# Part 3: the order of the uses of the shared PSUM bank, with the waits and engine steps that follow it

A Trainium2 kernel in raw Bass, reviewed for correctness before it was run.

## The reference

~~~python
import numpy as np
import jax
import jax.numpy as jnp
def _softmax(x, axis=-1):
    return jax.nn.softmax(x, axis=axis)
def _gelu(x):
    return jax.nn.gelu(x, approximate=True)
def _silu(x):
    return jax.nn.silu(x)
def _sigmoid(x):
    return jax.nn.sigmoid(x)
def _layernorm(x, axis=-1, eps=1e-05):
    m = jnp.mean(x, axis=axis, keepdims=True)
    v = jnp.var(x, axis=axis, keepdims=True)
    return (x - m) / jnp.sqrt(v + eps)
def _scatter_add(tgt, idx, src, axis=0):
    return tgt.at[idx].add(src)
def _segment_sum(src, seg, n):
    return jax.ops.segment_sum(src, seg, n)
kernel_name = 'mk_xattn_ffn_d2_seqx_r4_7c2863'
def setup_inputs(seed: int=0):
    np.random.seed(seed)
    _w = jnp.asarray
    def _rec_inputs():
        import jax
        import jax.numpy as jnp
        _rk = jax.random.key(seed)
        x = -0.0003929 + 0.9999 * jax.random.normal(jax.random.fold_in(_rk, 1), (8, 256, 256), jnp.float32)
        _lenS = 256 - jax.random.randint(jax.random.fold_in(_rk, 7), (8,), 0, max(1, 256 // 4) + 1, jnp.int32)
        _lenS2 = 256 - jax.random.randint(jax.random.fold_in(_rk, 8), (8,), 0, max(1, 256 // 4) + 1, jnp.int32)
        _ctx_768P = jax.random.normal(jax.random.fold_in(_rk, 11), (8, 16, 192), jnp.float32)
        _ctx_768c = jax.random.dirichlet(jax.random.fold_in(_rk, 511), 0.3 * jnp.ones((16,), jnp.float32), (8, 256))
        _ctx_768t = jnp.einsum('bsk,bkd->bsd', _ctx_768c, _ctx_768P)
        _ctx_768t = _ctx_768t * jax.lax.rsqrt(jnp.mean(jnp.square(_ctx_768t)) + 1e-12) * 0.953939
        ctx_768 = 0.00095986 + 0.999812 * (_ctx_768t + 0.3 * jax.random.normal(jax.random.fold_in(_rk, 611), (8, 256, 192), jnp.float32))
        _validS = jnp.arange(256)[None, :] < _lenS[:, None]
        _validS2 = jnp.arange(256)[None, :] < _lenS2[:, None]
        _causal = jnp.tril(jnp.ones((256, 256), dtype=bool))
        mask_BxS2_bf1 = jnp.ones((8, 256), dtype=bool)
        return (x, ctx_768, mask_BxS2_bf1)
    x, ctx_768, mask_BxS2_bf1 = _rec_inputs()
    def _L0_xattn_setup():
        import jax, jax.numpy as jnp
        import numpy as np
        DIM = 256
        CTX_DIM = 192
        HEADS = 16
        key = jax.random.key(seed)
        ks = jax.random.split(key, 7)
        B, N, M = (4, 1024, 64)
        x = jax.random.normal(ks[0], (B, N, DIM), dtype=jnp.float32)
        context = jax.random.normal(ks[1], (B, M, CTX_DIM), dtype=jnp.float32)
        context_mask = jnp.ones((B, M), dtype=bool)
        s_d = 1.0 / np.sqrt(DIM)
        s_c = 1.0 / np.sqrt(CTX_DIM)
        Wq = jax.random.normal(ks[2], (DIM, DIM), dtype=jnp.float32) * s_d
        Wk = jax.random.normal(ks[3], (CTX_DIM, DIM), dtype=jnp.float32) * s_c
        Wv = jax.random.normal(ks[4], (CTX_DIM, DIM), dtype=jnp.float32) * s_c
        Wo = jax.random.normal(ks[5], (DIM, DIM), dtype=jnp.float32) * s_d
        return {'x': x, 'context': context, 'context_mask': context_mask, 'Wq': Wq, 'Wk': Wk, 'Wv': Wv, 'Wo': Wo}
    _L0_xattn_all = _L0_xattn_setup()
    _L0_xattn_in = {k: v for k, v in _L0_xattn_all.items() if k in ('Wq', 'Wk', 'Wv', 'Wo')}
    del _L0_xattn_all
    def _L0_ffn_setup():
        import jax, jax.numpy as jnp
        import numpy as np
        B, SEQ, DIM = (2, 1024, 256)
        E, S = (8, 128)
        HID = 4 * DIM
        SCALE = DIM ** 0.5
        def rmsnorm(x, gamma):
            n = jnp.linalg.norm(x, axis=-1, keepdims=True)
            return x / jnp.maximum(n, 1e-12) * SCALE * gamma
        key = jax.random.key(seed)
        ks = jax.random.split(key, 4)
        w_init = lambda k, shape: jax.random.normal(k, shape, dtype=jnp.float32) * 0.02
        return {'x': jax.random.normal(ks[0], (B, SEQ, DIM), dtype=jnp.float32), 'norm_gamma': jnp.ones((DIM,), jnp.float32), 'slot_norm_gamma': jnp.ones((DIM,), jnp.float32), 'slot_embeds': jax.random.normal(ks[1], (E, S, DIM), dtype=jnp.float32), 'w1': w_init(ks[2], (E, DIM, HID)), 'b1': jnp.zeros((E, HID), jnp.float32), 'w2': w_init(ks[3], (E, HID, DIM)), 'b2': jnp.zeros((E, DIM), jnp.float32)}
    _L0_ffn_all = _L0_ffn_setup()
    _L0_ffn_in = {k: v for k, v in _L0_ffn_all.items() if k in ('norm_gamma', 'slot_norm_gamma', 'slot_embeds', 'w1', 'b1', 'w2', 'b2')}
    del _L0_ffn_all
    def _L1_xattn_setup():
        import jax, jax.numpy as jnp
        import numpy as np
        N_HEADS = 16
        D_HEAD = 64
        key = jax.random.key(seed)
        ks = jax.random.split(key, 7)
        B, SQ, SKV = (2, 512, 512)
        D_MODEL, D_COND, D_ATTN = (256, 192, N_HEADS * D_HEAD)
        return {'x': jax.random.normal(ks[0], (B, SQ, D_MODEL), jnp.float32), 'cond': jax.random.normal(ks[1], (B, SKV, D_COND), jnp.float32), 'w_q': jax.random.normal(ks[2], (D_MODEL, D_ATTN), jnp.float32) * D_MODEL ** (-0.5), 'w_k': jax.random.normal(ks[3], (D_COND, D_ATTN), jnp.float32) * D_COND ** (-0.5), 'w_v': jax.random.normal(ks[4], (D_COND, D_ATTN), jnp.float32) * D_COND ** (-0.5), 'w_out': jax.random.normal(ks[5], (D_ATTN, D_MODEL), jnp.float32) * D_ATTN ** (-0.5), 'b_out': jnp.zeros((D_MODEL,), jnp.float32)}
    _L1_xattn_all = _L1_xattn_setup()
    _L1_xattn_in = {k: v for k, v in _L1_xattn_all.items() if k in ('w_q', 'w_k', 'w_v', 'w_out', 'b_out')}
    del _L1_xattn_all
    def _L1_ffn_setup():
        import jax, jax.numpy as jnp
        import numpy as np
        DIM = 256
        def _reference_tuple_inner(x, W_r, W_k, W_v, mu_r, mu_k):
            B, T, C = x.shape
            x_prev = jnp.concatenate([jnp.zeros((B, 1, C), x.dtype), x[:, :-1, :]], axis=1)
            xr = mu_r * x + (1.0 - mu_r) * x_prev
            xk = mu_k * x + (1.0 - mu_k) * x_prev
            r = jax.nn.sigmoid(jnp.einsum('btc,dc->btd', xr, W_r))
            k = jnp.einsum('btc,dc->btd', xk, W_k)
            k_act = jnp.square(jax.nn.relu(k))
            out = r * jnp.einsum('btc,dc->btd', k_act, W_v)
            new_state = x[:, -1, :]
            return (out, new_state)
        key = jax.random.key(seed)
        ks = jax.random.split(key, 6)
        B, T, C = (8, 512, DIM)
        x = jax.random.normal(ks[0], (B, T, C), dtype=jnp.float32)
        s = 1.0 / np.sqrt(C)
        W_r = jax.random.uniform(ks[1], (C, C), jnp.float32, -s, s)
        W_k = jax.random.uniform(ks[2], (C, C), jnp.float32, -s, s)
        W_v = jax.random.uniform(ks[3], (C, C), jnp.float32, -s, s)
        mu_r = jax.random.uniform(ks[4], (C,), jnp.float32)
        mu_k = jax.random.uniform(ks[5], (C,), jnp.float32)
        return {'x': x, 'W_r': W_r, 'W_k': W_k, 'W_v': W_v, 'mu_r': mu_r, 'mu_k': mu_k}
    _L1_ffn_all = _L1_ffn_setup()
    _L1_ffn_in = {k: v for k, v in _L1_ffn_all.items() if k in ('W_r', 'W_k', 'W_v', 'mu_r', 'mu_k')}
    del _L1_ffn_all
    return {'x': x, 'ctx_768': ctx_768, 'mask_BxS2_bf1': mask_BxS2_bf1, 'L0_xattn_Wq': _L0_xattn_in['Wq'], 'L0_xattn_Wk': _L0_xattn_in['Wk'], 'L0_xattn_Wv': _L0_xattn_in['Wv'], 'L0_xattn_Wo': _L0_xattn_in['Wo'], 'L0_ffn_norm_gamma': _L0_ffn_in['norm_gamma'], 'L0_ffn_slot_norm_gamma': _L0_ffn_in['slot_norm_gamma'], 'L0_ffn_slot_embeds': _L0_ffn_in['slot_embeds'], 'L0_ffn_w1': _L0_ffn_in['w1'], 'L0_ffn_b1': _L0_ffn_in['b1'], 'L0_ffn_w2': _L0_ffn_in['w2'], 'L0_ffn_b2': _L0_ffn_in['b2'], 'L1_xattn_w_q': _L1_xattn_in['w_q'], 'L1_xattn_w_k': _L1_xattn_in['w_k'], 'L1_xattn_w_v': _L1_xattn_in['w_v'], 'L1_xattn_w_out': _L1_xattn_in['w_out'], 'L1_xattn_b_out': _L1_xattn_in['b_out'], 'L1_ffn_W_r': _L1_ffn_in['W_r'], 'L1_ffn_W_k': _L1_ffn_in['W_k'], 'L1_ffn_W_v': _L1_ffn_in['W_v'], 'L1_ffn_mu_r': _L1_ffn_in['mu_r'], 'L1_ffn_mu_k': _L1_ffn_in['mu_k']}
def reference(x, ctx_768, mask_BxS2_bf1, L0_xattn_Wq, L0_xattn_Wk, L0_xattn_Wv, L0_xattn_Wo, L0_ffn_norm_gamma, L0_ffn_slot_norm_gamma, L0_ffn_slot_embeds, L0_ffn_w1, L0_ffn_b1, L0_ffn_w2, L0_ffn_b2, L1_xattn_w_q, L1_xattn_w_k, L1_xattn_w_v, L1_xattn_w_out, L1_xattn_b_out, L1_ffn_W_r, L1_ffn_W_k, L1_ffn_W_v, L1_ffn_mu_r, L1_ffn_mu_k):
    import jax
    import jax.numpy as jnp
    def _L0_xattn_ref(x, context, context_mask, Wq, Wk, Wv, Wo):
        import jax, jax.numpy as jnp
        import numpy as np
        DIM = 256
        CTX_DIM = 192
        HEADS = 16
        B, N, _ = x.shape
        M = context.shape[1]
        hd = DIM // HEADS
        scale = hd ** (-0.5)
        q = (x @ Wq).reshape(B, N, HEADS, hd).transpose(0, 2, 1, 3)
        k = (context @ Wk).reshape(B, M, HEADS, hd).transpose(0, 2, 1, 3)
        v = (context @ Wv).reshape(B, M, HEADS, hd).transpose(0, 2, 1, 3)
        scores = jnp.einsum('bhid,bhjd->bhij', q, k) * scale
        max_neg = -jnp.finfo(scores.dtype).max
        scores = jnp.where(context_mask[:, None, None, :], scores, max_neg)
        attn = jax.nn.softmax(scores, axis=-1)
        out = jnp.einsum('bhij,bhjd->bhid', attn, v)
        out = out.transpose(0, 2, 1, 3).reshape(B, N, DIM)
        return out @ Wo
    def _L0_ffn_ref(x, norm_gamma, slot_norm_gamma, slot_embeds, w1, b1, w2, b2):
        import jax, jax.numpy as jnp
        import numpy as np
        B, SEQ, DIM = (2, 1024, 256)
        E, S = (8, 128)
        HID = 4 * DIM
        SCALE = DIM ** 0.5
        def rmsnorm(x, gamma):
            n = jnp.linalg.norm(x, axis=-1, keepdims=True)
            return x / jnp.maximum(n, 1e-12) * SCALE * gamma
        xn = rmsnorm(x, norm_gamma)
        sn = rmsnorm(slot_embeds, slot_norm_gamma)
        logits = jnp.einsum('bnd,esd->bnes', xn, sn)
        dispatch = jax.nn.softmax(logits, axis=1)
        b, n, e, s = logits.shape
        combine = jax.nn.softmax(logits.reshape(b, n, e * s), axis=-1)
        slots = jnp.einsum('bnd,bnes->besd', xn, dispatch)
        h = jnp.einsum('besd,edh->besh', slots, w1) + b1[None, :, None, :]
        h = jax.nn.gelu(h, approximate=False)
        eo = jnp.einsum('besh,ehd->besd', h, w2) + b2[None, :, None, :]
        eo = eo.reshape(b, e * s, DIM)
        out = jnp.einsum('bmd,bnm->bnd', eo, combine)
        return out
    def _L1_xattn_ref(x, cond, w_q, w_k, w_v, w_out, b_out):
        import jax, jax.numpy as jnp
        import numpy as np
        N_HEADS = 16
        D_HEAD = 64
        B, SQ, _ = x.shape
        SKV = cond.shape[1]
        scale = D_HEAD ** (-0.5)
        q = (x @ w_q).reshape(B, SQ, N_HEADS, D_HEAD)
        k = (cond @ w_k).reshape(B, SKV, N_HEADS, D_HEAD)
        v = (cond @ w_v).reshape(B, SKV, N_HEADS, D_HEAD)
        attn = jnp.einsum('bqhd,bkhd->bhqk', q, k) * scale
        attn = jax.nn.softmax(attn, axis=-1)
        out = jnp.einsum('bhqk,bkhd->bqhd', attn, v).reshape(B, SQ, N_HEADS * D_HEAD)
        return out @ w_out + b_out
    def _L1_ffn_ref(x, W_r, W_k, W_v, mu_r, mu_k):
        import jax, jax.numpy as jnp
        import numpy as np
        DIM = 256
        def _reference_tuple_inner(x, W_r, W_k, W_v, mu_r, mu_k):
            B, T, C = x.shape
            x_prev = jnp.concatenate([jnp.zeros((B, 1, C), x.dtype), x[:, :-1, :]], axis=1)
            xr = mu_r * x + (1.0 - mu_r) * x_prev
            xk = mu_k * x + (1.0 - mu_k) * x_prev
            r = jax.nn.sigmoid(jnp.einsum('btc,dc->btd', xr, W_r))
            k = jnp.einsum('btc,dc->btd', xk, W_k)
            k_act = jnp.square(jax.nn.relu(k))
            out = r * jnp.einsum('btc,dc->btd', k_act, W_v)
            new_state = x[:, -1, :]
            return (out, new_state)
        return _reference_tuple_inner(x, W_r, W_k, W_v, mu_r, mu_k)[0]
    x = x + _L0_xattn_ref(_layernorm(x, axis=-1), ctx_768, mask_BxS2_bf1, L0_xattn_Wq, L0_xattn_Wk, L0_xattn_Wv, L0_xattn_Wo)
    x = x + _L0_ffn_ref(_layernorm(x, axis=-1), L0_ffn_norm_gamma, L0_ffn_slot_norm_gamma, L0_ffn_slot_embeds, L0_ffn_w1, L0_ffn_b1, L0_ffn_w2, L0_ffn_b2)
    x = x + _L1_xattn_ref(_layernorm(x, axis=-1), ctx_768, L1_xattn_w_q, L1_xattn_w_k, L1_xattn_w_v, L1_xattn_w_out, L1_xattn_b_out)
    x = x + _L1_ffn_ref(_layernorm(x, axis=-1), L1_ffn_W_r, L1_ffn_W_k, L1_ffn_W_v, L1_ffn_mu_r, L1_ffn_mu_k)
    return x
_drawn_inputs = setup_inputs
def setup_inputs(seed=0):
    import zlib
    import numpy as np
    out = dict(_drawn_inputs(seed))
    spreads = {'L0_ffn_norm_gamma': (1.0, 0.2),
     'L0_ffn_slot_norm_gamma': (1.0, 0.2),
     'L0_ffn_b1': (0.0, 0.277),
     'L0_ffn_b2': (0.0, 0.1),
     'L1_xattn_b_out': (0.0, 0.1)}
    factors = {'L1_ffn_W_r': 3.291, 'L1_ffn_mu_r': 8.0}
    for name, (base, spread) in spreads.items():
        noise = np.random.default_rng([zlib.crc32(name.encode()), seed]).standard_normal(out[name].shape)
        drawn = base * np.exp(spread * noise) if base else spread * noise
        out[name] = jnp.asarray(drawn.astype(out[name].dtype))
    for name, factor in factors.items():
        out[name] = (out[name] * factor).astype(out[name].dtype)
    return out
~~~

## The kernel before

This version passed the check below.

Parts that the change does not touch are left out, as marked.

~~~python
from contextlib import ExitStack
import concourse.bass as bass
from concourse import mybir
F32 = mybir.dt.float32
F32R = mybir.dt.float32r
U8 = mybir.dt.uint8
I32 = mybir.dt.int32
ALU = mybir.AluOpType
ACT = mybir.ActivationFunctionType
AX = mybir.AxisListType
P = 128
MASKED = 2.0 ** 100
LN_EPS = 1e-5
EXP_MAX = 80.0
RMS_FLOOR = 1e-24
ROOT_GUESS = float(0x5F375A00)
LN_STEPS = 14
RMS_STEPS = 15
def terms(a_hi, a_lo, b_hi, b_lo):
    return ((a_hi, b_hi), (a_lo, b_hi), (a_hi, b_lo))
def halves(bank):
    return bank.rearrange("p (a n) -> p a n", a=2)
# ... lines 23 to 31 left out
class Buffers:
    def __init__(self, sb, sem, i, KC, N, D):
        NT, DT = N // P, D // P
# ... lines 35 to 61 left out
        self.sum_taken = sem(f"sum_taken{i}")
        self.g_ready = sem(f"g_ready{i}")
        self.g_hi = sem(f"g_hi{i}")
        self.g_lo = sem(f"g_lo{i}")
        self.ctx_hi_made = sem(f"ctx_hi_made{i}")
        self.ctx_lo_made = sem(f"ctx_lo_made{i}")
# ... lines 68 to 70 left out
def xattn_ffn_kernel(nc, a, out):
    B, N, D = a["x"].shape
    C = a["ctxT"].shape[1]
    KC = C // 2
    H = 16
# ... lines 76 to 78 left out
    E, S, _ = a["slots"].shape
    HID = a["w1"].shape[2]
    NT = N // P
    DT = D // P
    G = 4
    GH = H // G
    RH = 2 * HD0
    MOVES = 4 * GH + 1
    VW = P + 32
    M = E * S
    PAIRS = E // 2
    HT = HID // P
    HP = H // 2
    BH = B // 2
    assert N == 256 and D == 256 and S == P and HD0 == 16 and HD1 == 64 and B == 8 and HT == 8
    x1_dram = nc.dram_tensor("x1_dram", (B, P, NT, D), F32, kind="Internal").ap()
    slots_dram = nc.dram_tensor("slots_dram", (E, P, DT, B, S), F32, kind="Internal").ap()
    comb_dram = nc.dram_tensor("comb_dram", (B, P, E, N), F32, kind="Internal").ap()
    eo_dram = nc.dram_tensor("eo_dram", (E, P, B, D), F32, kind="Internal").ap()
    with ExitStack() as ctx:
        place = ExitStack()
        def sb(name, shape, dt):
            return place.enter_context(nc.sbuf_tensor(name, shape, dt))
        def sem(name):
            return ctx.enter_context(nc.semaphore(name))
        ps_s = ctx.enter_context(nc.psum_tensor("ps_s", [P, 2, 512], F32))
        ps_t = ctx.enter_context(nc.psum_tensor("ps_t", [P, 2, 512], F32))
        ps_o = ctx.enter_context(nc.psum_tensor("ps_o", [P, 2, 512], F32))
        ps_yg = ctx.enter_context(nc.psum_tensor("ps_yg", [P, 2, 512], F32))
        ps_y = ps_yg[:, 0, :]
        ps_g = ps_yg[:, 1, :]
        ident = ctx.enter_context(nc.sbuf_tensor("ident", [P, P], F32))
# ... lines 111 to 140 left out
        with ExitStack() as sub:
            raw0 = sub.enter_context(nc.sbuf_tensor("raw0", [P, 3584], F32))
            slot_raw = sub.enter_context(nc.sbuf_tensor("slot_raw", [P, E, D], F32))
# ... lines 144 to 148 left out
        def both(name, shape, dt):
            return ctx.enter_context(nc.sbuf_tensor(name, shape, dt))
# ... lines 151 to 265 left out
        SPLIT_STEPS = (0, 1, 3, 4)
        HU = 2 * HT
        NSPLIT = 10
# ... lines 269 to 376 left out
        def turns(engine, turn):
# ... lines 378 to 382 left out
            turn(B, (-1,))
        def base_of(uses, b):
            def count(i, off):
                return sum((1, u[2], u[3])[i] for u in uses.values() if u[1] == off)
# ... lines 387 to 395 left out
            return base
        def use_of(uses, b, has, key):
            if key not in uses or uses[key][1] not in has:
                return None
            before = [u for k, u in uses.items() if k < key and u[1] in has]
            number, by_act, by_dve = base_of(uses, b)
            return (uses[key][0], uses[key][1], number + len(before), by_act + sum(u[2] for u in before),
                    by_dve + sum(u[3] for u in before))
        RAW = {"wq0": slice(0, 1024), "wk0": slice(1024, 2048), "wv0": slice(2048, 2560), "wo0": slice(2560, 3584)}
        SEQ1 = [("head", h) for h in range(12)] + [("slots", j) for j in range(PAIRS)] + \
               [("head", h) for h in range(12, H)]
        USES1 = {0: ("q1", 0, 1, 1), 1: ("k1", 0, 1, 1), 3: ("v1", 0, 1, 1), 5: ("xT", 1, 1, 1), 7: ("q0", 1, 1, 1),
                 8: ("rT", -1, 1, 1), 9: ("logit0", -1, 1, 0), 10: ("logit1", -1, 1, 0), 11: ("logit2", -1, 1, 0),
                 12: ("logit3", -1, 1, 0), 13: ("k0", 1, 1, 1), 14: ("v0", 1, 1, 1), 16: ("comb0", -1, 1, 0),
                 17: ("comb1", -1, 1, 0), 18: ("comb2", -1, 1, 0), 19: ("comb3", -1, 1, 0)}
        def unit1(b, n):
# ... lines 412 to 419 left out
        def use1(b, has, n):
            use = use_of(USES1, b, has, n)
            return use and (use[0], use[1], use[2], use[4])
        def part1_pe(pe):
# ... lines 424 to 438 left out
            def use_g(b, has, n):
# ... lines 440 to 442 left out
                name, off, i, s = use
                pe.wait_ge(w.g_hi, since(i))
                pe.wait_ge(w.g_lo, since(s))
                kind, k = name[:-1], name[-1]
                if name == "xT":
                    pe.wait_ge(w.xn_made, b + off + 1)
                    last = pe_transposes(w.xn, ps_g)
# ... lines 450 to 477 left out
                else:
                    pe.wait_ge(comb_ready, (b + off) * NT + NT)
                    for i2 in range(2):
                        for t in range(NT):
                            m = (2 * int(k) + i2) * P
                            last = nc.tensor.transpose(halves(ps_g)[:, i2, t * P:t * P + P],
                                                       comb[:, t, m:m + P], ident[:, :])
                last.then_inc(w.g_ready, 1)
            def scores(b, has, n):
                kind, k, u = unit1(b, n)
# ... lines 488 to 495 left out
                else:
                    pe.wait_ge(w.g_hi, use1(b, has, 10 if k < PAIRS // 2 else 12)[2] + 1)
                    for i in range(2):
                        for t in range(NT):
# ... lines 500 to 502 left out
            def product(b, has, n):
# ... lines 504 to 507 left out
                if kind == "head":
# ... lines 509 to 516 left out
                    if k == 0:
                        pe.wait_ge(w.g_lo, base_of(USES1, b)[2])
                    if k == 2 * GH:
                        pe.wait_ge(w.g_lo, use1(b, has, 3)[3] + 1)
                    col = (k % GH) * P
                    for t in range(NT):
# ... lines 523 to 562 left out
        def part1_act(act):
# ... lines 564 to 569 left out
            def copy_g(b, has, n):
# ... lines 571 to 573 left out
                name, off, i, s = use
                act.wait_ge(w.g_ready, i + 1)
                kind, k = name[:-1], name[-1]
                if name == "xT":
                    nc.scalar.activation(w.xT_hi[:, :, :], halves(ps_g), ACT.Copy).then_inc(w.g_hi, 1)
                elif name == "rT":
                    nc.scalar.activation(rT_hi[:, :, :], halves(ps_g), ACT.Copy).then_inc(w.g_hi, 1)
                elif kind == "q":
                    act.wait_ge(w.g_lo, since(s))
                    nc.scalar.activation(q_full[:, :, :], halves(ps_g), ACT.Copy).then_inc(w.g_hi, 1)
                elif kind == "k":
                    j = int(k)
                    act.wait_ge(qk_moved[j], (b + off) * MOVES * 16)
                    nc.scalar.activation(k_hi[:, 2 * j:2 * j + 2, :], halves(ps_g), ACT.Copy).then_inc(w.g_hi, 1)
                elif kind == "v":
                    j = int(k)
                    act.wait_ge(w.pv_done, since(units_of_half(b, j)))
                    vv = v_pad[:, :, 2 * j:2 * j + 2, :].rearrange("p t g (j w) -> p t (g j) w", w=VW)
                    for t in range(NT):
                        last = nc.scalar.activation(vv[:, t, :, 0:HD0],
                                                    ps_g[:, t * P:t * P + P].rearrange("p (j d) -> p j d", d=HD0),
                                                    ACT.Copy)
                    last.then_inc(w.g_hi, 1)
                elif kind == "logit":
                    t, half = int(k) % 2, int(k) // 2
                    act.wait_ge(cexp_ready, (b + off) * NT)
                    act.wait_ge(w.scores_ready, b * NU1 - PAIRS)
                    nc.scalar.activation(logit[:, t, half * 512:half * 512 + 512], ps_g, ACT.Copy).then_inc(w.g_hi, 1)
                else:
                    act.wait_ge(comb_stored, (b + off) * 16)
                    nc.scalar.activation(combT[:, 2 * int(k):2 * int(k) + 2, :], halves(ps_g),
                                         ACT.Copy).then_inc(w.g_hi, 1)
            def store_slots(b, j):
                act.wait_ge(slot_copied, b * PAIRS + j + 1)
# ... lines 608 to 610 left out
            def turn(b, has):
                for n in range(NU1):
# ... lines 613 to 622 left out
                    if n == 5 and 1 in has:
                        act.wait_ge(w.ctx_loaded, b * 16 + 32)
                        if 0 in has:
                            act.wait_ge(w.g_ready, use1(b, has, 3)[2] + 1)
                        nc.scalar.activation(w.ctxT_hi[:, :, :], w.ctxT[:, :, :], ACT.Copy).then_inc(w.ctx_hi_made, 1)
                    if n == 9 and -1 in has:
# ... lines 629 to 631 left out
                    if n in (13, 14) and -1 in has:
                        t = n - 13
                        act.wait_ge(cmax_ready, (b - 1) * NT + t + 1)
                        act.wait_ge(cinv_ready, (b - 1) * NT)
                        act.wait_ge(w.g_ready, use1(b, has, 9)[2])
                        nc.scalar.activation(comb[:, t, :], logit[:, t, :], ACT.Exp, bias=comb_stat[:, 0, t:t + 1],
                                             accum_out=comb_stat[:, 1, t:t + 1]).then_inc(cexp_ready, 1)
# ... lines 639 to 642 left out
                if -1 in has:
                    store_slots(b, 2)
                    store_slots(b, 3)
                    act.wait_ge(w.g_hi, use1(b, has, 19)[2] + 1)
                    act.dma_start(comb_dram[b - 1, :, :, :], combT[:, :, :]).then_inc(comb_stored, 16)
            def copy_heads(b, g):
# ... lines 649 to 662 left out
        def part1_dve(dve):
# ... lines 664 to 702 left out
            def copy_g(b, has, n):
# ... lines 704 to 706 left out
                name, off, i, s = use
                dve.wait_ge(w.g_hi, i + 1)
                kind, k = name[:-1], name[-1]
                if name == "xT":
                    dve_lo(w.xT_lo[:, :, :], halves(ps_g), w.xT_hi[:, :, :]).then_inc(w.g_lo, 1)
                elif name == "rT":
                    dve_lo(rT_lo[:, :, :], halves(ps_g), rT_hi[:, :, :]).then_inc(w.g_lo, 1)
                elif kind == "q":
                    j = int(k)
                    dve.wait_ge(qk_moved[j], (b + off) * MOVES * 16)
                    qf = q_full[:, :, :].rearrange("p a n -> p (a n)").bitcast(F32)
                    nc.vector.scalar_tensor_tensor(q_mix[:, 2 * j:2 * j + 2, :].rearrange("p a n -> p (a n)"), qf,
                                                   lo_rows[:, 0:1], ps_g, ALU.mult, ALU.add).then_inc(w.g_lo, 1)
                elif kind == "k":
                    j = int(k)
                    dve_lo(k_lo[:, 2 * j:2 * j + 2, :], halves(ps_g), k_hi[:, 2 * j:2 * j + 2, :]).then_inc(w.g_lo, 1)
                else:
                    j = int(k)
                    vv = v_pad[:, :, 2 * j:2 * j + 2, :].rearrange("p t g (j w) -> p t (g j) w", w=VW)
                    for t in range(NT):
                        last = dve_lo(vv[:, t, :, HD0:2 * HD0],
                                      ps_g[:, t * P:t * P + P].rearrange("p (j d) -> p j d", d=HD0), vv[:, t, :, 0:HD0])
                    last.then_inc(w.g_lo, 1)
            def copy_heads(b, g):
                dve.wait_ge(w.oT_hi_ready, b * G + g + 1)
# ... lines 732 to 736 left out
            def turn(b, has):
                for n in range(NU1):
# ... lines 739 to 756 left out
                    if n == 4 and 1 in has:
                        if 0 in has:
                            dve.wait_ge(w.g_lo, use1(b, has, 0)[3])
                        dve_normed(x_norm, w.x_in, w.xn).then_inc(w.xn_made, 1)
                    if n == 5 and -1 in has:
# ... lines 762 to 783 left out
                    if n in (12, 13) and -1 in has:
                        t = n - 12
                        dve.wait_ge(w.g_hi, use1(b, has, 11 + t)[2] + 1)
                        nc.vector.tensor_reduce(comb_stat[:, 0, t:t + 1], logit[:, t, :], AX.X, ALU.max,
                                                negate=True).then_inc(cmax_ready, 1)
# ... lines 789 to 801 left out
        def part1_pool(pool):
# ... lines 803 to 813 left out
            def turn(b, has):
                for n in range(NU1):
# ... lines 816 to 821 left out
                    if n == 7 and -1 in has:
                        pool.wait_ge(xc_made, b)
                        pool.wait_ge(xr_lo_made, b - 1)
                        pool.wait_ge(w.g_ready, base_of(USES1, b)[0])
                        nc.gpsimd.tensor_tensor(xr[:, :, :], xc[:, :, :],
                                                gamma[:, :].unsqueeze(1).to_broadcast([P, NT, D]),
# ... lines 828 to 833 left out
        def part1_sp(sp):
# ... lines 835 to 845 left out
            def move_half(b, batch, has, j):
                sp.wait_ge(w.g_lo, use1(b, has, 13 if j == 0 else 1)[3] + 1)
                sp.sem_inc(sp_passed, 1)
                sp.wait_ge(w.scores_ready, since(units_of_half(b, j)))
# ... lines 850 to 895 left out
        PIECES = split_pieces()
# ... lines 897 to 929 left out
        EARLY = {12: 0, 13: 1, 14: 2}
# ... lines 931 to 1065 left out
            load(0)
            sp.dma_start(b1_sb[:, :, :], a["b1"].rearrange("e p h -> p e h")).then_inc(b_loaded, 16)
            sp.dma_start(b2_sb[:, :, :].rearrange("p e d -> p (e d)"),
                         a["b2"].rearrange("e d -> (e d)").partition_broadcast(P)).then_inc(b_loaded, 16)
            sp_weight(sp, 0)
            sp_weight(sp, 1)
            def expert(e, own, following):
                if not isinstance(e, int) or e > 0:
                    store(e - 1, 1)
                if following:
                    load(e + 1)
                if own and not following:
                    for i in range(2, len(W3)):
                        sp_weight(sp, i)
                if own:
                    store(e, 0)
            experts(sp, expert)
            sp.wait_ge(eo_stored[0], 16 * E)
            sp.wait_ge(eo_stored[1], 16 * E)
        USES3 = {(2 * p - 4, 1): (f"pair{p}", 0, 1, 1) for p in range(2, HP)} | {
            (1, 1): ("experts0", 1, 0, 1), (3, 1): ("v2", 0, 1, 1), (5, 1): ("experts1", 1, 0, 1),
            (7, 1): ("shift", -1, 1, 0), (9, 1): ("v3", 0, 1, 1), (11, 0): ("xT", 1, 1, 1),
            (11, 1): ("mix_k", -1, 1, 0), (12, 0): ("mix_r", -1, 0, 1), (12, 1): ("pair0", 1, 1, 1),
            (13, 1): ("v0", 1, 1, 1), (14, 0): ("mix_v", -1, 0, 1), (14, 1): ("pair1", 1, 1, 1),
            (15, 0): ("v1", 1, 1, 1)}
        def unit3(b, n):
            if isinstance(b, int) and ((b <= 0 and n < 0) or b < 0 or (b == B and n >= 0)):
                return None
            return b * H + n
        def pair_of(n):
            return ((n - 6) // 2, 0) if n >= 6 else ((n + H - 6) // 2, -1)
        def has_pair(b, off):
            return not isinstance(b, int) or 0 <= b + off < B
        def part3_pe(pe):
            w = u3
            pe.wait_ge(w3_lo, 2 * len(W3))
            pe.wait_ge(tables_made, 3)
            def use_g(b, has, key):
                use = use_of(USES3, b, has, key)
                if use is None:
                    return
                name, off, _, by_act, by_dve = use
                pe.wait_ge(w.g_hi, by_act)
                pe.wait_ge(w.g_lo, by_dve)
                nb = b + off
                if name[:7] == "experts":
# ... lines 1112 to 1129 left out
                elif name[:4] == "pair":
# ... lines 1131 to 1133 left out
                    for i, (wt, hi, lo) in enumerate(((wq1, w.xT_hi, w.xT_lo), (wk1, w.ctxT_hi, w.ctxT_lo))):
                        prods = [x for c in range(2) for x in terms(wt[:, 0, c, cols], wt[:, 1, c, cols],
                                                                    hi[:, c, :], lo[:, c, :])]
                        for k, (l, r) in enumerate(prods):
                            last = nc.tensor.matmul(halves(ps_g)[:, i, :], l, r, start=k == 0, stop=k == 5)
                elif name == "xT":
                    pe.wait_ge(w.xn_made, nb + 1)
                    last = pe_transposes(w.xn, ps_g)
                elif name == "shift":
                    pe.wait_ge(x3n_made, nb + 1)
                    last = pe_transposes(x3n, ps_g)
                elif name == "mix_k":
                    pe.wait_ge(mix_lo_made, nb + 1)
                    for m in range(DT):
                        mm = slice(m * P, m * P + P)
                        prods = [x for c in range(DT) for x in terms(wf[:, 0, 1, c, mm], wf[:, 1, 1, c, mm],
                                                                     mix_hi[:, 1, c, :], mix_lo[:, 1, c, :])]
                        for k, (l, r) in enumerate(prods):
                            last = nc.tensor.matmul(halves(ps_g)[:, m, :], l, r, start=k == 0, stop=k == 5)
                else:
                    if name == "mix_v":
                        pe.wait_ge(ka_lo_made, nb + 1)
                    i, hi, lo = (0, mix_hi[:, 0], mix_lo[:, 0]) if name == "mix_r" else (2, ka_hi, ka_lo)
                    for t in range(NT):
                        tt = slice(t * P, t * P + P)
                        prods = [x for c in range(DT) for x in terms(hi[:, c, tt], lo[:, c, tt],
                                                                     wf[:, 0, i, c, :], wf[:, 1, i, c, :])]
                        for k, (l, r) in enumerate(prods):
                            last = nc.tensor.matmul(halves(ps_g)[:, t, :], l, r, start=k == 0, stop=k == 5)
                last.then_inc(w.g_ready, 1)
            def scores(b, has, n):
                p, r = n // 2, slice(HD1 * (n % 2), HD1 * (n % 2) + HD1)
                if n % 2 == 0:
                    if p < 2:
                        pe.wait_ge(w.g_lo, base_of(USES3, b)[2] - 1)
                    else:
                        pe.wait_ge(w.g_lo, use_of(USES3, b, has, (2 * p - 4, 1))[4] + 1)
                pe.wait_ge(w.exp_ready, since(unit3(b, n) - 1))
                bank = halves(ps_s[:, n % 2, :])
                for q in range(NT):
                    qq = slice(q * P, q * P + P)
                    for k, (l, rr) in enumerate(terms(qk_hi[r, p % 2, 0, qq], qk_lo[r, p % 2, 0, qq],
                                                      qk_hi[r, p % 2, 1, :], qk_lo[r, p % 2, 1, :])):
                        last = nc.tensor.matmul(bank[:, q, :], l, rr, start=k == 0, stop=k == 2)
                last.then_inc(w.scores_ready, 1)
            def product(b, has, n):
                h, nb = (n, b) if n >= 0 else (n + H, b - 1)
                p = h // 2
                pe.wait_ge(w.prob_lo_ready, unit3(b, n) + 1)
                if h % 2 == 0:
                    pe.wait_ge(w.oT_lo_ready, since(nb * HP + p - 1))
                if h == 0:
                    pe.wait_ge(w.g_lo, base_of(USES3, b)[2])
                if h == H // 2:
                    pe.wait_ge(w.g_lo, use_of(USES3, b, has, (9, 1))[4] + 1)
                cols = slice(p * P, p * P + P)
                prods = [x for k in range(NT) for x in terms(v1_hi[:, k, cols], v1_lo[:, k, cols],
# ... lines 1191 to 1209 left out
        def part3_act(act):
            w = u3
            def copy_g(b, has, key):
                use = use_of(USES3, b, has, key)
                if use is None or not USES3[key][2]:
                    return
                name, off, number, _, _ = use
                nb = b + off
                act.wait_ge(w.g_ready, number + 1)
                if name[0] == "v":
                    t, half = int(name[1]) % 2, int(name[1]) // 2
                    act.wait_ge(w.pv_done, since(nb * H - (H // 2 if half == 0 else 0)))
                    nc.scalar.activation(v1_hi[:, t, half * 512:half * 512 + 512], ps_g, ACT.Copy).then_inc(w.g_hi, 1)
                elif name[:4] == "pair":
                    p = int(name[4])
                    act.wait_ge(w.scores_ready, since(nb * H + 2 * p - 2))
                    nc.scalar.activation(qk_hi[:, p % 2, :, :], halves(ps_g), ACT.Copy).then_inc(w.g_hi, 1)
                elif name == "xT":
                    nc.scalar.activation(w.xT_hi[:, :, :], halves(ps_g), ACT.Copy).then_inc(w.g_hi, 1)
                elif name == "shift":
                    act.wait_ge(mix_made, nb)
                    nc.scalar.activation(xs[:, :, 1:N + 1], halves(ps_g), ACT.Copy).then_inc(w.g_hi, 1)
                else:
                    act.wait_ge(ka_lo_made, nb)
                    nc.scalar.activation(scratch[:, 0, :, :], halves(ps_g), ACT.Relu).then_inc(w.g_hi, 1)
            def turn(b, has):
                for n in range(H):
                    copy_g(b, has, (n - 1, 1))
                    if unit3(b, n - 3) is not None:
                        act_unit_hi(act, w, unit3(b, n - 3), (n - 3) % 4)
                    if n % 2 == 0:
                        p, off = pair_of(n)
                        if has_pair(b, off):
                            act.wait_ge(w.pv_done, (b + off) * H + 2 * p + 2)
                            act.wait_ge(w.oproj_done, since((b + off) * HP + p - 1))
                            for i in range(2):
                                r = slice(HD1 * i, HD1 * i + HD1)
                                last = nc.scalar.activation(w.oT_hi[r, p % 2, :], halves(ps_o[:, p % 2, :])[r, i, :],
                                                            ACT.Copy)
                            last.then_inc(w.oT_hi_ready, 1)
                    if unit3(b, n) is not None:
                        act_unit_exp(act, w, unit3(b, n), n % 4)
                    if n in SPLIT_STEPS and 1 in has:
                        c = SPLIT_STEPS.index(n)
                        ee, to = slice(2 * c, 2 * c + 2), slice(2 * (c % 2), 2 * (c % 2) + 2)
                        act.wait_ge(comb_loaded, b * 16 + 32)
                        if c < 2:
                            act.wait_ge(w.g_ready, base_of(USES3, b)[0])
                        else:
                            act.wait_ge(w.g_ready, use_of(USES3, b, has, (1, 1))[2] + 1)
                        nc.scalar.activation(comb_s[:, 0, to, :], comb_raw[:, ee, :], ACT.Copy).then_inc(cs_hi, 1)
                        act.wait_ge(eo_loaded, b * 16 + 32)
                        nc.scalar.activation(eo_s[:, 0, to, :], eo_raw[:, ee, :], ACT.Copy).then_inc(cs_hi, 1)
                    if n == 9 and -1 in has:
                        act.wait_ge(mix_made, b)
                        act.wait_ge(w.g_ready, base_of(USES3, b)[0])
                        nc.scalar.activation(mix_hi[:, :, :, :], mixed[:, :, :, :], ACT.Copy).then_inc(mix_hi_made, 1)
                    if n == 11 and 1 in has:
                        act.wait_ge(w.ctx_loaded, b * 16 + 32)
                        if 0 in has:
                            act.wait_ge(w.g_ready, use_of(USES3, b, has, (10, 1))[2] + 1)
                        nc.scalar.activation(w.ctxT_hi[:, :, :], w.ctxT[:, :, :], ACT.Copy).then_inc(w.ctx_hi_made, 1)
                    if n == 13 and -1 in has:
                        act.wait_ge(ksq_done, b)
                        nc.scalar.activation(ka_hi[:, :, :], scratch[:, 1, :, :], ACT.Copy).then_inc(ka_hi_made, 1)
                        act.wait_ge(w.g_lo, use_of(USES3, b, has, (12, 0))[4] + 1)
                        nc.scalar.activation(gate[:, :, :], gate[:, :, :], ACT.Exp).then_inc(gate_exp, 1)
                    copy_g(b, has, (n, 0))
                if -1 in has:
                    act.wait_ge(out_made, b)
                    act.dma_start(out[b - 1, :, :].rearrange("(t p) d -> p t d", p=P), y_out[:, :, :]).then_inc(out_stored, 16)
            turns(act, turn)
            act.wait_ge(out_stored, 16 * B)
        def part3_dve(dve):
            w = u3
            dve.wait_ge(tables_loaded, 32)
            nc.vector.memset(xs[:, :, 0:1], 0.0).then_inc(tables_made, 1)
            for i in range(2):
                nc.vector.tensor_scalar(mu[:, i, 1, :], mu[:, i, 0, :], -1.0, 1.0, ALU.mult, ALU.add).then_inc(tables_made, 1)
            def read_g(b, has, key):
                use = use_of(USES3, b, has, key)
                if use is None or not USES3[key][3]:
                    return
                name, off, number, by_act, _ = use
                nb = b + off
                if USES3[key][2]:
                    dve.wait_ge(w.g_hi, by_act + 1)
                else:
                    dve.wait_ge(w.g_ready, number + 1)
                if name == "experts0":
                    dve.wait_ge(w.x_loaded, nb * 16 + 16)
                    dve.wait_ge(x2_made, nb)
                    nc.vector.tensor_tensor(x2_half[:, :, :], halves(ps_g), w.x_in[:, :, :], ALU.add).then_inc(w.g_lo, 1)
                elif name == "experts1":
                    dve.wait_ge(x2_biased, nb)
                    dve.wait_ge(w.g_lo, use_of(USES3, b, has, (1, 1))[4] + 1)
                    nc.vector.tensor_tensor(x2[:, :, :], halves(ps_g), x2_half[:, :, :], ALU.add).then_inc(w.g_lo, 1)
                elif name[0] == "v":
                    t, half = int(name[1]) % 2, int(name[1]) // 2
                    m = slice(half * 512, half * 512 + 512)
                    dve_lo(v1_lo[:, t, m], ps_g, v1_hi[:, t, m]).then_inc(w.g_lo, 1)
                elif name[:4] == "pair":
                    p = int(name[4])
                    dve_lo(qk_lo[:, p % 2, :, :], halves(ps_g), qk_hi[:, p % 2, :, :]).then_inc(w.g_lo, 1)
                elif name == "xT":
                    dve_lo(w.xT_lo[:, :, :], halves(ps_g), w.xT_hi[:, :, :]).then_inc(w.g_lo, 1)
                elif name == "mix_r":
                    dve.wait_ge(out_made, nb)
                    nc.vector.tensor_scalar(gate[:, :, :], halves(ps_g), -1.0, EXP_MAX, ALU.mult, ALU.min).then_inc(w.g_lo, 1)
                else:
                    dve.wait_ge(gate_step, nb * 2 + 2)
                    nc.vector.tensor_tensor(gate[:, :, :], halves(ps_g), gate[:, :, :], ALU.mult).then_inc(w.g_lo, 1)
            def turn(b, has):
                for n in range(H):
                    if unit3(b, n) is not None:
                        dve_unit_max(dve, w, unit3(b, n), n % 4)
# ... lines 1326 to 1345 left out
                        dve.wait_ge(w.oproj_done, b * HP)
                        dve.wait_ge(out_made, b - 1)
                        nc.vector.tensor_tensor(x3[:, :, :], halves(ps_y), x2_res[:, :, :], ALU.add).then_inc(w.sum_taken, 1)
                        dve.wait_ge(w.sum_taken, b)
                        for k in range(2):
                            dve_ln(dve, x3_norm, x3, (b - 1) * LN_STEPS, k)
                    if n == 5 and 0 in has:
                        dve.wait_ge(x2_biased, b + 1)
                        nc.vector.tensor_copy(x2_res[:, :, :], x2_bias[:, :, :]).then_inc(x2_moved, 1)
                    if n == 6 and -1 in has:
                        for k in range(2, 5):
                            dve_ln(dve, x3_norm, x3, (b - 1) * LN_STEPS, k)
                        dve.wait_ge(w.g_ready, base_of(USES3, b)[0])
                        dve_normed(x3_norm, x3, x3n).then_inc(x3n_made, 1)
                    if n == 6 and 1 in has:
                        dve.wait_ge(w.g_lo, use_of(USES3, b, has, (5, 1))[4] + 1)
                        dve.sem_inc(x2_made, 1)
                    if n in (7, 8) and 1 in has:
                        for k in range(2):
                            dve_ln(dve, x2_norm, x2, (b + 1) * LN_STEPS, 2 * (n - 7) + k)
                    if n == 9 and 1 in has:
                        dve_ln(dve, x2_norm, x2, (b + 1) * LN_STEPS, 4)
                        dve.wait_ge(w.g_ready, base_of(USES3, b)[0])
                        dve_normed(x2_norm, x2, w.xn).then_inc(w.xn_made, 1)
                    if n == 9 and -1 in has:
                        dve.wait_ge(w.g_hi, use_of(USES3, b, has, (7, 1))[3] + 1)
                        dve.wait_ge(ka_lo_made, b - 1)
                        for i in (1, 0):
                            for c in range(DT):
                                last = nc.vector.tensor_scalar(scratch[:, i, c, :], xs[:, c, 0:N], mu[:, i, 1, c:c + 1],
                                                               None, ALU.mult)
                        last.then_inc(mix_part_made, 1)
                        dve.wait_ge(mix_part_made, b)
                        dve.wait_ge(mix_lo_made, b - 1)
                        for i in (1, 0):
                            for c in range(DT):
                                last = nc.vector.scalar_tensor_tensor(mixed[:, i, c, :], xs[:, c, 1:N + 1],
                                                                      mu[:, i, 0, c:c + 1], scratch[:, i, c, :],
                                                                      ALU.mult, ALU.add)
                        last.then_inc(mix_made, 1)
                    if n == 12 and -1 in has:
                        dve.wait_ge(w.g_hi, use_of(USES3, b, has, (11, 1))[3] + 1)
                        nc.vector.tensor_tensor(scratch[:, 1, :, :], scratch[:, 0, :, :], scratch[:, 0, :, :],
                                                ALU.mult).then_inc(ksq_done, 1)
                    if n == 13 and -1 in has:
                        dve.wait_ge(gate_exp, b)
                        nc.vector.tensor_scalar(gate[:, :, :], gate[:, :, :], 1.0, None, ALU.add).then_inc(gate_step, 1)
                        dve.wait_ge(gate_step, b * 2 - 1)
                        nc.vector.reciprocal(gate[:, :, :], gate[:, :, :]).then_inc(gate_step, 1)
                    read_g(b, has, (n, 0))
                    if n == 15 and -1 in has:
                        dve.wait_ge(w.g_lo, use_of(USES3, b, has, (14, 0))[4] + 1)
                        dve.wait_ge(out_stored, b * 16 - 16)
                        nc.vector.tensor_tensor(y_out[:, :, :], gate[:, :, :], x3[:, :, :], ALU.add).then_inc(out_made, 1)
            turns(dve, turn)
        def part3_pool(pool):
            w = u3
            pool.wait_ge(tables_loaded, 32)
            def turn(b, has):
                for n in range(H):
                    if unit3(b, n - 1) is not None:
                        pool_unit_norm(pool, w, unit3(b, n - 1), (n - 1) % 4)
                    if n in SPLIT_STEPS and 1 in has:
                        c = SPLIT_STEPS.index(n)
                        ee, to = slice(2 * c, 2 * c + 2), slice(2 * (c % 2), 2 * (c % 2) + 2)
                        pool.wait_ge(cs_hi, (b + 1) * 2 * PAIRS + 2 * c + 2)
                        nc.gpsimd.tensor_tensor(eo_s[:, 1, to, :], eo_raw[:, ee, :], eo_s[:, 0, to, :].bitcast(F32),
                                                ALU.subtract).then_inc(es_lo, 1)
                    if n == 1 and 0 in has:
                        pool.wait_ge(x2_made, b + 1)
                        pool.wait_ge(x2_moved, b)
                        nc.gpsimd.tensor_tensor(x2_bias[:, :, :], x2[:, :, :],
                                                b_out[:, :].unsqueeze(1).to_broadcast([P, NT, D]),
                                                ALU.add).then_inc(x2_biased, 1)
                    if n == 9 and -1 in has:
                        pool.wait_ge(mix_hi_made, b)
                        nc.gpsimd.tensor_tensor(mix_lo[:, :, :, :].rearrange("p i c n -> p (i c n)"),
                                                mixed[:, :, :, :].rearrange("p i c n -> p (i c n)"),
                                                mix_hi[:, :, :, :].rearrange("p i c n -> p (i c n)").bitcast(F32),
                                                ALU.subtract).then_inc(mix_lo_made, 1)
                    if n == 11 and 1 in has:
                        pool.wait_ge(w.ctx_hi_made, b + 2)
                        nc.gpsimd.tensor_tensor(w.ctxT_lo[:, :, :], w.ctxT[:, :, :], w.ctxT_hi[:, :, :].bitcast(F32),
                                                ALU.subtract).then_inc(w.ctx_lo_made, 1)
                    if n == 13 and -1 in has:
                        pool.wait_ge(ka_hi_made, b)
                        nc.gpsimd.tensor_tensor(ka_lo[:, :, :], scratch[:, 1, :, :], ka_hi[:, :, :].bitcast(F32),
                                                ALU.subtract).then_inc(ka_lo_made, 1)
            turns(pool, turn)
        def part3_sp(sp):
            w = u3
            sp.dma_start(mu[:, :, 0, :], a["mu"]).then_inc(tables_loaded, 16)
            sp.dma_start(b_out[:, :], a["b_out"].partition_broadcast(P)).then_inc(tables_loaded, 16)
            def turn(b, has):
                if 1 in has:
                    sp.wait_ge(x2_made, b + 1)
                    sp.sem_inc(sp_passed, 1)
                    sp.dma_start(w.x_in[:, :, :], x1_dram[b + 1, :, :, :]).then_inc(w.x_loaded, 16)
                    sp.wait_ge(cs_lo, (b + 1) * PAIRS)
                    sp.sem_inc(sp_passed, 1)
                    sp.dma_start(comb_raw[:, :, :], comb_dram[b + 1, :, :, :]).then_inc(comb_loaded, 16)
                    sp.wait_ge(es_lo, (b + 1) * PAIRS)
                    sp.sem_inc(sp_passed, 1)
                    sp.dma_start(eo_raw[:, :, :], eo_dram[:, :, b + 1, :].rearrange("e p d -> p e d")).then_inc(eo_loaded, 16)
                    sp.wait_ge(w.ctx_lo_made, b + 1)
# ... lines 1451 to 1489 left out
def kernel(**inputs):
# ... lines 1491 to 1529 left out
    for name, v in arrays.items():
        v = np.ascontiguousarray(v)
        fed[f"in_{name}"] = v
        aps[name] = nc.dram_tensor(f"in_{name}", v.shape, mybir.dt.from_np(v.dtype), kind="ExternalInput").ap()
    out = nc.dram_tensor("out", i["x"].shape, F32, kind="ExternalOutput").ap()
# ... lines 1535 to 1538 left out
~~~

## The change

The change moves part of the third part's shared-bank work among the sixteen head steps of a turn. `experts0`, `xT`, `mix_k`, `mix_r`, `v1` and `mix_v` take new slots in `USES3`, and `mix_v` becomes the last use of a turn. The DVE, ACT and Pool steps that feed or drain those uses move with them: the time mix is split over steps 8 and 9, the LayerNorm result is made at step 10, and the gate work runs at steps 13 and 14. The thresholds on `g_ready`, `g_hi` and `g_lo` are still derived from the table, and the first score waits are adjusted to the new tail.

~~~diff
--- before.py
+++ after.py
@@ -1082,13 +1082,13 @@
             experts(sp, expert)
             sp.wait_ge(eo_stored[0], 16 * E)
             sp.wait_ge(eo_stored[1], 16 * E)
         USES3 = {(2 * p - 4, 1): (f"pair{p}", 0, 1, 1) for p in range(2, HP)} | {
-            (1, 1): ("experts0", 1, 0, 1), (3, 1): ("v2", 0, 1, 1), (5, 1): ("experts1", 1, 0, 1),
-            (7, 1): ("shift", -1, 1, 0), (9, 1): ("v3", 0, 1, 1), (11, 0): ("xT", 1, 1, 1),
-            (11, 1): ("mix_k", -1, 1, 0), (12, 0): ("mix_r", -1, 0, 1), (12, 1): ("pair0", 1, 1, 1),
-            (13, 1): ("v0", 1, 1, 1), (14, 0): ("mix_v", -1, 0, 1), (14, 1): ("pair1", 1, 1, 1),
-            (15, 0): ("v1", 1, 1, 1)}
+            (2, 0): ("experts0", 1, 0, 1), (3, 1): ("v2", 0, 1, 1), (5, 1): ("experts1", 1, 0, 1),
+            (7, 1): ("shift", -1, 1, 0), (9, 1): ("v3", 0, 1, 1), (11, 1): ("xT", 1, 1, 1),
+            (12, 0): ("mix_k", -1, 1, 0), (12, 1): ("pair0", 1, 1, 1), (13, 0): ("mix_r", -1, 0, 1),
+            (13, 1): ("v0", 1, 1, 1), (14, 0): ("v1", 1, 1, 1), (14, 1): ("pair1", 1, 1, 1),
+            (15, 0): ("mix_v", -1, 0, 1)}
         def unit3(b, n):
             if isinstance(b, int) and ((b <= 0 and n < 0) or b < 0 or (b == B and n >= 0)):
                 return None
             return b * H + n
@@ -1164,9 +1164,9 @@
             def scores(b, has, n):
                 p, r = n // 2, slice(HD1 * (n % 2), HD1 * (n % 2) + HD1)
                 if n % 2 == 0:
                     if p < 2:
-                        pe.wait_ge(w.g_lo, base_of(USES3, b)[2] - 1)
+                        pe.wait_ge(w.g_lo, base_of(USES3, b)[2] - 1 + p)
                     else:
                         pe.wait_ge(w.g_lo, use_of(USES3, b, has, (2 * p - 4, 1))[4] + 1)
                 pe.wait_ge(w.exp_ready, since(unit3(b, n) - 1))
                 bank = halves(ps_s[:, n % 2, :])
@@ -1255,9 +1255,9 @@
                         act.wait_ge(comb_loaded, b * 16 + 32)
                         if c < 2:
                             act.wait_ge(w.g_ready, base_of(USES3, b)[0])
                         else:
-                            act.wait_ge(w.g_ready, use_of(USES3, b, has, (1, 1))[2] + 1)
+                            act.wait_ge(w.g_ready, use_of(USES3, b, has, (2, 0))[2] + 1)
                         nc.scalar.activation(comb_s[:, 0, to, :], comb_raw[:, ee, :], ACT.Copy).then_inc(cs_hi, 1)
                         act.wait_ge(eo_loaded, b * 16 + 32)
                         nc.scalar.activation(eo_s[:, 0, to, :], eo_raw[:, ee, :], ACT.Copy).then_inc(cs_hi, 1)
                     if n == 9 and -1 in has:
@@ -1268,12 +1268,12 @@
                         act.wait_ge(w.ctx_loaded, b * 16 + 32)
                         if 0 in has:
                             act.wait_ge(w.g_ready, use_of(USES3, b, has, (10, 1))[2] + 1)
                         nc.scalar.activation(w.ctxT_hi[:, :, :], w.ctxT[:, :, :], ACT.Copy).then_inc(w.ctx_hi_made, 1)
-                    if n == 13 and -1 in has:
+                    if n == 14 and -1 in has:
                         act.wait_ge(ksq_done, b)
                         nc.scalar.activation(ka_hi[:, :, :], scratch[:, 1, :, :], ACT.Copy).then_inc(ka_hi_made, 1)
-                        act.wait_ge(w.g_lo, use_of(USES3, b, has, (12, 0))[4] + 1)
+                        act.wait_ge(w.g_lo, use_of(USES3, b, has, (13, 0))[4] + 1)
                         nc.scalar.activation(gate[:, :, :], gate[:, :, :], ACT.Exp).then_inc(gate_exp, 1)
                     copy_g(b, has, (n, 0))
                 if -1 in has:
                     act.wait_ge(out_made, b)
@@ -1301,9 +1301,9 @@
                     dve.wait_ge(x2_made, nb)
                     nc.vector.tensor_tensor(x2_half[:, :, :], halves(ps_g), w.x_in[:, :, :], ALU.add).then_inc(w.g_lo, 1)
                 elif name == "experts1":
                     dve.wait_ge(x2_biased, nb)
-                    dve.wait_ge(w.g_lo, use_of(USES3, b, has, (1, 1))[4] + 1)
+                    dve.wait_ge(w.g_lo, use_of(USES3, b, has, (2, 0))[4] + 1)
                     nc.vector.tensor_tensor(x2[:, :, :], halves(ps_g), x2_half[:, :, :], ALU.add).then_inc(w.g_lo, 1)
                 elif name[0] == "v":
                     t, half = int(name[1]) % 2, int(name[1]) // 2
                     m = slice(half * 512, half * 512 + 512)
@@ -1362,40 +1362,41 @@
                         dve.sem_inc(x2_made, 1)
                     if n in (7, 8) and 1 in has:
                         for k in range(2):
                             dve_ln(dve, x2_norm, x2, (b + 1) * LN_STEPS, 2 * (n - 7) + k)
-                    if n == 9 and 1 in has:
+                    if n == 10 and 1 in has:
                         dve_ln(dve, x2_norm, x2, (b + 1) * LN_STEPS, 4)
                         dve.wait_ge(w.g_ready, base_of(USES3, b)[0])
                         dve_normed(x2_norm, x2, w.xn).then_inc(w.xn_made, 1)
-                    if n == 9 and -1 in has:
+                    if n == 8 and -1 in has:
                         dve.wait_ge(w.g_hi, use_of(USES3, b, has, (7, 1))[3] + 1)
                         dve.wait_ge(ka_lo_made, b - 1)
                         for i in (1, 0):
                             for c in range(DT):
                                 last = nc.vector.tensor_scalar(scratch[:, i, c, :], xs[:, c, 0:N], mu[:, i, 1, c:c + 1],
                                                                None, ALU.mult)
                         last.then_inc(mix_part_made, 1)
+                    if n == 9 and -1 in has:
                         dve.wait_ge(mix_part_made, b)
                         dve.wait_ge(mix_lo_made, b - 1)
                         for i in (1, 0):
                             for c in range(DT):
                                 last = nc.vector.scalar_tensor_tensor(mixed[:, i, c, :], xs[:, c, 1:N + 1],
                                                                       mu[:, i, 0, c:c + 1], scratch[:, i, c, :],
                                                                       ALU.mult, ALU.add)
                         last.then_inc(mix_made, 1)
-                    if n == 12 and -1 in has:
-                        dve.wait_ge(w.g_hi, use_of(USES3, b, has, (11, 1))[3] + 1)
+                    if n == 13 and -1 in has:
+                        dve.wait_ge(w.g_hi, use_of(USES3, b, has, (12, 0))[3] + 1)
                         nc.vector.tensor_tensor(scratch[:, 1, :, :], scratch[:, 0, :, :], scratch[:, 0, :, :],
                                                 ALU.mult).then_inc(ksq_done, 1)
-                    if n == 13 and -1 in has:
+                    if n == 14 and -1 in has:
                         dve.wait_ge(gate_exp, b)
                         nc.vector.tensor_scalar(gate[:, :, :], gate[:, :, :], 1.0, None, ALU.add).then_inc(gate_step, 1)
                         dve.wait_ge(gate_step, b * 2 - 1)
                         nc.vector.reciprocal(gate[:, :, :], gate[:, :, :]).then_inc(gate_step, 1)
                     read_g(b, has, (n, 0))
                     if n == 15 and -1 in has:
-                        dve.wait_ge(w.g_lo, use_of(USES3, b, has, (14, 0))[4] + 1)
+                        dve.wait_ge(w.g_lo, use_of(USES3, b, has, (15, 0))[4] + 1)
                         dve.wait_ge(out_stored, b * 16 - 16)
                         nc.vector.tensor_tensor(y_out[:, :, :], gate[:, :, :], x3[:, :, :], ALU.add).then_inc(out_made, 1)
             turns(dve, turn)
         def part3_pool(pool):
@@ -1426,9 +1427,9 @@
                     if n == 11 and 1 in has:
                         pool.wait_ge(w.ctx_hi_made, b + 2)
                         nc.gpsimd.tensor_tensor(w.ctxT_lo[:, :, :], w.ctxT[:, :, :], w.ctxT_hi[:, :, :].bitcast(F32),
                                                 ALU.subtract).then_inc(w.ctx_lo_made, 1)
-                    if n == 13 and -1 in has:
+                    if n == 14 and -1 in has:
                         pool.wait_ge(ka_hi_made, b)
                         nc.gpsimd.tensor_tensor(ka_lo[:, :, :], scratch[:, 1, :, :], ka_hi[:, :, :].bitcast(F32),
                                                 ALU.subtract).then_inc(ka_lo_made, 1)
             turns(pool, turn)
~~~

## The check

The check is the build for the chip, then a run in the instruction-level simulator with its race detector on. The run must end, and the outputs must be finite and agree with the reference within bounds. The ways it can end:

A. it passes
B. a data race: two accesses to the same memory (SBUF, PSUM or DRAM) that nothing orders, a PSUM bank conflict among them
C. a semaphore race: a wait that different increments can meet, or an increment or clear that is not ordered with a wait and can change what the wait sees
D. deadlock or hang: instructions wait on each other for ever, whether the build finds the cycle, the simulator stops, or the run times out
E. NaN or inf turns up in an output or on the way
F. wrong values: finite, but they differ from the reference by more than the check allows
G. a read of memory that was never written or still holds another tile's data, or an access out of bounds
H. the build refuses the kernel: no space, an operand or instruction that the hardware rules do not allow, or a check of the builder such as low-precision accumulation
I. the chip stops the program with an error

## The review, before the run

**Keys and counts.** The table holds the same uses with the same offsets and ACT/DVE flags, so per-turn totals do not change. DVE reads are 7 for offset 1, 8 for offset 0 and 2 for offset -1. Every visible lookup names a live key: (2,0), (5,1), (7,1), (9,1), (10,1), (12,0), (13,0), (15,0) and `(2 * p - 4, 1)`. The tuple index also fits each wait: [3] for `mix_k` on `g_hi`, [4] for `mix_r` and `mix_v` on `g_lo`.

**Score waits, the riskiest line.** `base_of(USES3, b)[2] - 1 + p` must cover pair0 for p=0 and pair1 for p=1.
- Before turn 0, only offset 1 has run, so base is 7. The reads are experts0, experts1, xT, pair0, v0, v1, pair1. p=0 waits for 6 (pair0 is the 4th) and p=1 waits for 7, which is pair1.
- Before turn 1, base is 22 and pair1 is again last, because turn 0 has no offset -1. p=1 needs all 22 and gets them.
- From turn 2 on, `mix_v` is last, so base-1 already includes pair1. p=1 also waits for `mix_v`, which was issued in the previous turn, so this adds no cycle.

The old `- 1` would now be short for p=1 in turns 0 and 1; `+ p` closes that.

**Deadlock around pair0 and pair1.** ACT's copy of pair0 waits for `scores_ready` through head 13. The next use is now (13,0), and PE holds that use until the copy is done. So scores(13) must come before `use_g` (13,0). The PE turn is left out, but the old v1 at (15,0) waited for the pair1 copy, which waits for scores(15). That version passed, so scores(n) precedes (n,0).

A use at (n,0) that needs both copies of (n-1,1) also existed before, at 14 and 15. A use at (n,1) that needs both copies of (n,0) existed at step 11.

**Steps 13 to 15.**
- DVE 13 reads pair0, squares after `mix_k`'s Relu copy, then reads `mix_r`.
- ACT 14 copies v0, makes `ka_hi` after `ksq_done`, waits for the `mix_r` read, exponentiates the gate, then copies v1.
- DVE 14 reads v0, waits for `gate_exp`, makes `gate_step` 2b-1 and 2b, then reads v1.
- PE then issues pair1, scores(15) and `mix_v`, which needs Pool's step 14 `ka_lo`.

Each wait points to earlier work. In the last turn only offset -1 runs, and the chain still ends in `out_made`.

**Buffers.**
- `ps_g`: each PE use waits for all earlier ACT and DVE counts, and DVE follows ACT through `g_hi`. No bank overlap.
- `scratch`: the step 8 write waits for `ka_lo_made` b-1, which implies the old square and `ka_hi` read are done. The Relu write follows `mix_made` through `mix_hi`, `mix_lo` and `mix_k`.
- `xs`: the next shift copy waits for `mix_made`. `mix_part_made` orders the two DVE halves.
- `mix_hi`, `mix_lo`: rewritten only after `g_ready` reaches the turn's base, so the later `mix_r` slot is covered.
- `ka_hi`, `ka_lo`: the new write follows this turn's `mix_k` on the in-order PE, hence last turn's `mix_v`.
- `gate`: `mix_r` waits for `out_made`; later steps wait for `g_lo`, `gate_exp` and `gate_step`.
- `w.xn`: made at DVE step 10 after `g_ready` base, and read by `xT` at (11,1) behind `xn_made`.
- `xT_hi`: rewritten after pair7, because `xT` follows it on PE; pair0 waits for both halves.
- `v1_hi`: the earlier v1 copy needs 8b+8b+8 products, that is heads 0 to 7 of batch b, finished around step 11.
- `comb_s`, `eo_s`: chunks 2 and 3 wait for `g_ready` of (2,0).
- `x2_half`: experts1 waits for `g_lo` of (2,0).

**Numerics and build.** Operands, shapes and arithmetic are unchanged. No new allocation or instruction form appears.

Least trust: the omitted PE and DVE turn bodies, where a special case for an old slot could hide, and the pair0 to `mix_r` adjacency.

Chances: A 88%, B 3%, C 1%, D 4%, E 0.5%, F 2%, G 0.5%, H 1%, I 0%.

Forecast: A

## The result

The version passed the check.

## Why

The move holds because the shown part-3 thresholds on `g_ready`, `g_hi` and `g_lo` are computed from `USES3`, and the waits that name a key were moved with their uses.

**Bank `ps_g`.** Every PE use first waits with `pe.wait_ge(w.g_hi, by_act)` and `pe.wait_ge(w.g_lo, by_dve)` for all earlier copies. Reordering the table reorders these thresholds too. Totals stay at 7, 8 and 2 DVE reads for offsets 1, 0 and -1.

**Keys that changed meaning.** This is where a small slip could hide.
- `use_of` returns `None` for a missing key. A leftover `(1, 1)` would therefore stop the build when indexed.
- `(12, 0)` was `mix_r` and is now `mix_k`. Had ACT kept it before the gate `ACT.Exp`, the wait would have counted the reads before `mix_k` plus one, which is met by `pair0` when offset 1 is active. There, the `v0` copy at the top of ACT's step 14 still follows `mix_r` through PE. Where `mix_r` runs without offset 1, as in the final turn, the next DVE count is `mix_r` itself.
- `(14, 0)` was `mix_v` and is now `v1`. Had the `y_out` add kept it, turns with offset 1 would have waited for the wrong read. A turn without offset 1, such as the final one, would have indexed `None` and stopped the build.

The change gives `(13, 0)` and `(15, 0)` at these two places. It also moves the wait of the DVE square from `(11, 1)`, which was `mix_k` and is now `xT`, to `(12, 0)`.

**Score waits.** Before turn 0 the DVE base is 7, with `pair0` fourth and `pair1` seventh. Before turn 1 it is 22, with `pair1` again last. `- 1 + p` gives 6 then 7, and 21 then 22, so each pair is covered. From turn 2 `mix_v` is last, and base - 1 already includes `pair1`. Keeping `- 1` would make this one line too low in turns 0 and 1. That need not have failed: `pair2` at (0, 1) waits for the full base on PE, apparently before scores(2).

**`pair0` beside `mix_r`.** ACT copies `pair0` only after head 13's scores. `mix_r` at (13, 0) is now the next PE use and waits for that copy. In code order, PE must therefore issue scores(13) before the use. The old `v1` at (15, 0) followed `pair1`, whose copy needs head 15's scores, so the passing earlier version already relied on that order. The reverse order would have closed a cycle.

**Gate chain.** DVE reads `mix_r` at the end of step 13. ACT at step 14 waits for that read and exponentiates. DVE at step 14 waits for `gate_exp`, adds one, waits on `gate_step`, and takes the reciprocal. The DVE read of `mix_v` waits for `gate_step` at `nb * 2 + 2`. The `ka` path runs through `ksq_done`, `ka_hi_made` and `ka_lo_made` before `mix_v`.

**Reused buffers.**
- `v1_hi` half 0 needs 16b + 8 products. ACT already waited for that number at step 12, copying `oT` of pair 3.
- `scratch` waits for `ka_lo_made` of the turn before, and `mix_part_made` orders the two halves of the mix.
- `ka_hi` is rewritten after this turn's `mix_k` copy, which follows the last `mix_v` on PE.
- `w.xn` waits for `base_of(USES3, b)[0]`, which counts the last `xT`.

Not settled: the PE turn body, part of the DVE turn and the middle of `base_of` are left out, so their order is inferred from the passing runs. The slips above were not run, and no timing is shown.

## On a chip

The pass does not time the kernel or show its results on silicon. The Trainium skill's PSUM page says the hardware does not arbitrate two engines on one bank and quadrant but raises an error; the waits on `g_ready`, `g_hi` and `g_lo` order the part-3 uses of `ps_g` in the code shown. A chip run was not run.

## The review in hindsight

The forecast was right. Two steps decided it: counting the DVE reads for turns 0, 1 and 2, and using the old `v1` slot at (15, 0) to fix the order of scores and uses within a PE step without seeing it.

One step was right about its own line but left something out: "The old `- 1` would now be short for p=1 in turns 0 and 1; `+ p` closes that." The line's own threshold would be short, but `pair2` sits at (0, 1), and its `pe.wait_ge(w.g_lo, by_dve)` already asks for the whole base, apparently before scores(2). The `+ p` may therefore be a second guard; the PE turn order that would settle this is left out.

The review also checked that each lookup names a live key, and it matched the tuple indices to `mix_k`, `mix_r` and `mix_v`. It did not point out that an old key can still exist under another use: a kept (12, 0) before the gate `ACT.Exp` would not have failed at the lookup, while a kept (14, 0) would have stopped the build in the first turn without offset 1. The lines were correct, so nothing was lost.

## What to carry to other kernels

When waits are derived from a table and the table is reordered, list every wait that names a key by hand. Look hardest at keys that still exist but now belong to another use. Recount thresholds of the form "base minus a constant" for the first and last turns, where some uses are absent and another use becomes the last. Where a use moves next to one whose copy needs later work of the same engine, check that this work is issued before the moved use.
